# A change to a kernel

A Trainium2 kernel in raw Bass. Each change is traced through the code before it is run; then its result is given, and at the end why.

## The inputs

From the reference program:

~~~python
kernel_name = 'mk_gnn_resnorm_d4_gnn_r32_0a8a3d'
~~~

The reference program's inputs, by name, type and shape:

~~~text
x: float32 [3125, 256]
src: int32 [50000]
dst: int32 [50000]
edge_attr_10: float32 [50000, 10]
edge_attr_4: float32 [50000, 4]
L0_gnn_w_in: float32 [256, 256]
L0_gnn_b_in: float32 [256]
L0_gnn_ln1_g: float32 [2, 256]
L0_gnn_ln1_b: float32 [2, 256]
L0_gnn_ln2_g: float32 [2, 256]
L0_gnn_ln2_b: float32 [2, 256]
L0_gnn_wq: float32 [2, 256, 256]
L0_gnn_bq: float32 [2, 256]
L0_gnn_wk: float32 [2, 256, 256]
L0_gnn_bk: float32 [2, 256]
L0_gnn_wv: float32 [2, 256, 256]
L0_gnn_bv: float32 [2, 256]
L0_gnn_wo: float32 [2, 256, 256]
L0_gnn_bo: float32 [2, 256]
L0_gnn_w1: float32 [2, 256, 1024]
L0_gnn_b1: float32 [2, 1024]
L0_gnn_w2: float32 [2, 1024, 256]
L0_gnn_b2: float32 [2, 256]
L1_gnn_W: float32 [256, 64]
L1_gnn_Wl: float32 [4, 64]
L1_gnn_Wr: float32 [4, 64]
L1_gnn_b: float32 [64]
L2_gnn_W1: float32 [256, 256]
L2_gnn_b1: float32 [256]
L2_gnn_W2: float32 [256, 256]
L2_gnn_b2: float32 [256]
L2_gnn_a: float32 [1]
L3_gnn_w_00_0: float32 [64, 64]
L3_gnn_w_11_0: float32 [64, 64]
L3_gnn_w_01_1: float32 [64, 64]
L3_gnn_w_10_1: float32 [64, 64]
L3_gnn_fc_w1: float32 [10, 64]
L3_gnn_fc_w2: float32 [64, 1]
~~~

## The kernel

This version passes the check below. Parts that the changes do not touch are left out, as marked.

~~~python
import numpy as np
import concourse.bass as bass
# ... lines 3 to 8 stand in the diff
NN = 3125
NE = 50000
W = 25
NP = W * 128
C = 391
T = 416
G = T // 4
SB = 26
L = SB * 128
# ... lines 18 to 20 left out
class Queue:
    def __init__(self, nc, eng, name):
        self.eng = eng
        self.sem = nc.alloc_semaphore("done_" + name)
        self.n = 0
        self.seen = {}
    def wait(self, *marks):
        for m in marks:
            if m is None:
                continue
            sem, v = m
            k = id(sem)
            if self.seen.get(k, 0) < v:
                self.eng.wait_ge(sem, v)
                self.seen[k] = v
    def mark(self, ins):
        ins.then_inc(self.sem, 1)
        self.n += 1
        return (self.sem, self.n)
class Slot:
    def __init__(self, nc, name):
        self.sem = nc.alloc_semaphore(name)
        self.n = 0
    def mark(self, ins):
        ins.then_inc(self.sem, 16)
        self.n += 16
        return (self.sem, self.n)
def program(nc, a, out, dbg=None, stop=99):
    v = Queue(nc, nc.vector, "dve")
    s = Queue(nc, nc.scalar, "act")
    p = Queue(nc, nc.tensor, "pe")
    g = Queue(nc, nc.gpsimd, "pool")
    y = Queue(nc, nc.sync, "sp")
    V, S, P, GP, SY = nc.vector, nc.scalar, nc.tensor, nc.gpsimd, nc.sync
# ... lines 55 to 65 stand in the diff
        ap = arena[:, o:o + n]
        if len(dims) == 1:
            return ap
        names = "abcd"[:len(dims)]
        return ap.rearrange("p (%s) -> p %s" % (" ".join(names), " ".join(names)),
                            **{names[i]: dims[i] for i in range(len(dims))})
    o_pa = take(T * 8)
    o_pb = take(T * 2)
    o_misc = take(4 * T + 1280)
    o_B = take(L + 8)
    o_S = take(T * 16)
    o_acc = take(W * 272)
# ... lines 78 to 87 stand in the diff
    mo = [o_misc]
    def misc(*dims, dt=F):
        ap = view(mo[0], *dims)
        mo[0] += int(np.prod(dims))
        assert mo[0] <= o_misc + 4 * T + 1280
        return ap if dt == F else ap.bitcast(dt)
    wd_i = misc(T, dt=I)
    ws_i = misc(T, dt=I)
    isrc = misc(T, dt=I)
    idst = misc(T, dt=I)
    ident = misc(128)
    iota = misc(128)
    ones = misc(128)
    tri = misc(128)
    sh_f = misc(128)
    sh_b = misc(128)
    g0 = misc(1)
    g1 = misc(1)
# ... lines 106 to 119 stand in the diff
    g.mark(GP.memset(ones, 1.0))
    g.mark(GP.memset(tri, 1.0))
    g.mark(GP.memset(sh_f, 0.0))
    g.mark(GP.memset(sh_b, 0.0))
    g.mark(GP.memset(g0, 0.0))
    m = g.mark(GP.memset(g1, 0.0))
    g.wait(m)
    def sel(t, base, mult, op, fill, pat=[[-1, 128]]):
        return g.mark(GP.affine_select(out=t, in_=t, compare_op=op, fill=fill, base=base,
                                       pattern=pat, channel_multiplier=mult))
    sel(ident, 0, 1, ALU.not_equal, 1.0)
# ... lines 131 to 135 left out
    m_i = g.mark(GP.iota(iota.bitcast(I), [[1, 128]], base=0, channel_multiplier=0))
    tstart = view(o_S, T)
    g.mark(GP.iota(tstart.bitcast(I), [[128, T]], base=0, channel_multiplier=0))
    m_i = g.mark(GP.iota(pcol.bitcast(I), [[0, 1]], base=0, channel_multiplier=1))
    v.wait(m_i)
# ... lines 141 to 146 stand in the diff
    OHB = view(big, 25, C)
    FS = view(big + 9776, 25, C)
    assert big + 2 * 9776 <= o_w
    kf = view(o_w, C)
# ... lines 151 to 154 left out
    PW = view(o_ring, C, 8)
# ... lines 156 to 167 left out
    if dbg is not None:
        v.wait(v.mark(V.memset(PB, 0.0)))
    m0 = v.mark(V.memset(srci, NP))
    m1 = v.mark(V.memset(dsti, NP))
    m2 = v.mark(V.memset(PW, 0.0))
    y.wait(m2)
    for (dst_t, nm) in ((srci, "src"), (dsti, "dst")):
        ldc.mark(SY.dma_start(dst_t[0:127, :], a[nm][0:127 * C].rearrange("(p c) -> p c", c=C)))
        ml = ldc.mark(SY.dma_start(dst_t[127:128, 0:NE - 127 * C],
# ... lines 177 to 180 left out
    ldc.mark(SY.dma_start(at4[0:127], a["edge_attr_4"][0:127 * C, :].rearrange("(p c) k -> p c k", c=C)))
    fc1 = view(o_B + 2400, 64)
    fc2 = view(o_B + 2470, 1)
    ldc.mark(SY.dma_start(fc1[0:10, :], a["L3_gnn_fc_w1"]))
    ldc.mark(SY.dma_start(fc2[0:64, :], a["L3_gnn_fc_w2"]))
    ldc.mark(SY.dma_start(a_bc, a["L2_gnn_a"].rearrange("(o k) -> o k", o=1).to_broadcast([128, 1])))
    m_ld = ldc.mark(SY.dma_start(at4[127:128, 0:NE - 127 * C, :],
                                 a["edge_attr_4"][127 * C:NE, :].rearrange("(o c) k -> o c k", o=1)))
    emb = [view(o_acc + i * 512, 512) for i in range(4)]
# ... lines 190 to 197 left out
    for i in range(NC4 + 1):
        if i < NC4:
# ... lines 200 to 211 left out
            m_silu[i] = s.mark(S.activation(hid[i % 2][0:64, 0:w4], bank[i % 2][0:64, 0:w4], ACT.Silu,
                                            scale=float(np.float32(1) / np.float32(np.sqrt(10.0)))))
# ... lines 214 to 228 left out
    m_pw = v.mark(V.tensor_tensor(PW[:, :, 2:6], at4, rr.unsqueeze(2).to_broadcast([128, C, 4]), ALU.mult))
    m_pw = v.mark(V.memset(PW[:, :, 7:8], 1.0))
    def buckets(field_int, nb, b0, dense_base, padded):
# ... lines 232 to 240 left out
        mc = v.mark(V.tensor_tensor(cnt[:, 1:nb], lastF[:, 1:nb], lastF[:, 0:nb - 1], ALU.subtract))
        p.wait(mc)
# ... lines 243 to 260 left out
        v.wait(v.mark(V.tensor_tensor(off[:, 1:nb], off[:, 1:nb], lastF[:, 0:nb - 1], ALU.subtract)))
        v.wait(v.mark(V.tensor_scalar(off[:, 0:nb], off[:, 0:nb], -1.0, None, ALU.add)))
        fb = FS[:, 0:nb, :]
        v.wait(v.mark(V.tensor_tensor(fb, fb, off[:, 0:nb].unsqueeze(2).to_broadcast([128, nb, C]), ALU.add)))
        v.wait(v.mark(V.tensor_tensor(fb, fb, OHB[:, 0:nb, :], ALU.mult)))
        v.wait(v.mark(V.tensor_reduce(t1, fb.rearrange("p b c -> p c b"), AX, ALU.add)))
# ... lines 267 to 270 left out
    def scatter(targets, rows, words, src_tile, m_pos, m_src):
        g.wait(m_pos, m_src)
        for c in range(C):
            k = c % KS
            if sct[k].n:
                g.wait((sct[k].sem, sct[k].n))
# ... lines 277 to 279 left out
        return [(sct[k].sem, sct[k].n) for k in range(KS)]
# ... lines 281 to 292 left out
    def reload(targets, ncol, words, dst, marks):
        y.wait(*marks)
        n = ncol * words
        parts = [view(o_acc + k * 3328, n) for k in range(KS)]
        y.wait((v.sem, v.n))
# ... lines 298 to 301 left out
        mm = v.mark(V.tensor_tensor(parts[2], parts[2], parts[3], ALU.add))
        v.wait(mm)
        mm = v.mark(V.tensor_tensor(dst, parts[0], parts[2], ALU.add))
# ... lines 305 to 313 left out
    def padded_rows():
# ... lines 315 to 319 left out
        v.wait(v.mark(V.scalar_tensor_tensor(posf, t1, float(T), posf, ALU.mult, ALU.add)))
        v.wait(v.mark(V.tensor_scalar(kf, kf, float(W), 1e6, ALU.is_ge, ALU.mult)))
        v.wait(v.mark(V.tensor_tensor(posf, posf, kf, ALU.add)))
        return v.mark(V.tensor_copy(posi, posf))
    def windows(wi):
        wide = view(o_acc, T, 24)
        v.wait(v.mark(V.tensor_tensor(wide, tstart.unsqueeze(2).to_broadcast([128, T, 24]),
                                      base[:, 1:25].unsqueeze(1).to_broadcast([128, T, 24]), ALU.is_ge)))
        v.wait(v.mark(V.tensor_reduce(wi, wide, AX, ALU.add)))
# ... lines 329 to 344 left out
    marks = scatter(tg1, R1, 8, PW, mpos, m_pw)
# ... lines 346 to 359 left out
    mm = reload(tg1, C, 8, PW.rearrange("p c k -> p (c k)"), marks)
# ... lines 361 to 372 left out
    v.wait(v.mark(V.tensor_scalar(T4[:, :, 3], T4[:, :, 2], -PADKEY, PADKEY, ALU.mult, ALU.add)))
    v.wait(v.mark(V.tensor_tensor(T4[:, :, 1], T4[:, :, 1], T4[:, :, 3], ALU.add)))
    v.wait(v.mark(V.scalar_tensor_tensor(PB[:, :, 1], wf_s, -128.0, T4[:, :, 1], ALU.mult, ALU.add)))
# ... lines 376 to 378 left out
    v.wait(v.mark(V.tensor_scalar(PA[:, :, 7], PA[:, :, 7], -PADKEY, PADKEY, ALU.mult, ALU.add)))
# ... lines 380 to 385 left out
    bank_rd = [None] * 8
    def to_scan(src, dst, m_src):
        p.wait(m_src)
        last = None
        for q in range(0, SB, 4):
            n = min(4, SB - q)
            bk = (q // 4) % 4
            p.wait(bank_rd[bk])
            for k in range(n):
                mm = P.matmul(bank[bk][:, k * 128:(k + 1) * 128],
                              src[:, (q + k) * 128:(q + k + 1) * 128],
                              ident, start=True, stop=True)
# ... lines 398 to 400 left out
    def from_scan(src, m_src, use):
        p.wait(m_src)
        for j in range(SB):
            bk = j % 4
            p.wait(bank_rd[bk])
            mt = p.mark(P.matmul(bank[bk][:, 0:128], src[:, j * 128:(j + 1) * 128], ident, start=True, stop=True))
# ... lines 407 to 415 left out
    v.wait(v.mark(V.tensor_scalar(B[:, 0:L], B[:, 0:L], NEG, None, ALU.mult)))
# ... lines 417 to 426 left out
    def put_flag(j, ps, mt):
        v.wait(mt)
# ... lines 429 to 438 left out
    p.wait((v.sem, v.n))
# ... lines 440 to 444 left out
    def segment_max(SP, FB, BB, m_in):
        v.wait(m_in)
        for back in (False, True):
            dst = BB if back else FB
            st = B[:, 1:L + 1][:, ::-1] if back else B[:, 0:L]
            sp = SP[:, ::-1] if back else SP
            dv = dst[:, ::-1] if back else dst
            v.wait(v.mark(V.tensor_tensor_scan(dv, st, sp, NEG, ALU.add, ALU.max)))
            end = dst[:, 0:1] if back else dst[:, L - 1:L]
            p.wait((v.sem, v.n))
# ... lines 455 to 469 left out
            p.wait((v.sem, v.n))
# ... lines 471 to 473 left out
            v.wait(v.mark(V.tensor_tensor_scan(dv, st, sp, ccol, ALU.add, ALU.max)))
# ... lines 475 to 478 left out
    def all_done(*qs):
        return [(q.sem, q.n) for q in qs]
    def fence(*qs):
        ms = all_done(v, s, p, g)
        for q in qs:
            q.wait(*[m for m in ms if m[0] is not q.sem or q is not p])
    def load_w(ap, src):
        return wl.mark(SY.dma_start(ap, src))
    MS = view(o_sm + 256 + 520, 2 * W)
    RS = view(o_sm + 256 + 580, W)
    EP = view(o_sm + 256 + 610, 1)
    m_ep = v.mark(V.memset(EP, 1e-5))
    ST = view(o_sm + 960, 6 * W)
    def ln_stats(X):
# ... lines 493 to 499 left out
        ms = s.mark(S.activation(RS, MS.rearrange("p (w k) -> p w k", k=2)[:, :, 1], ACT.Sqrt, bias=EP))
        v.wait(m, ms)
# ... lines 502 to 504 left out
    def normed(dst, src, w):
        return V.tensor_scalar(dst, src, MS[:, 2 * w:2 * w + 1], RS[:, w:w + 1], ALU.subtract, ALU.mult)
    XN = view(o_ring, 2, 256)
    XT = view(o_ring + 512, 2, 512)
    OUTB = view(o_ring + 1536, 2, 768)
    def transposed(n, get, after, gb=None):
        done = [None] * n
        cp = [None] * n
        def first(w):
            ap, m = get(w)
            p.wait(m, bank_rd[w % 2])
            for k in range(2):
                mm = P.matmul(bank[w % 2][:, k * 128:(k + 1) * 128], ap[:, k * 128:(k + 1) * 128], ident,
                              start=True, stop=True)
            mt = p.mark(mm)
            s.wait(mt)
            if w >= 2:
                s.wait(done[w - 2])
            for k in range(2):
                o = XT[:, w % 2, k * 128:(k + 1) * 128]
                i = bank[w % 2][:, k * 128:(k + 1) * 128]
                if gb is None:
                    cp[w] = s.mark(S.activation(o, i, ACT.Copy))
                else:
                    cp[w] = s.mark(S.activation(o, i, ACT.Identity, scale=gb[0][:, k:k + 1], bias=gb[1][:, k:k + 1]))
            bank_rd[w % 2] = cp[w]
            return mt
# ... lines 532 to 538 left out
    def proj(xt, wt, cols, bk):
        for k in range(2):
            mm = P.matmul(bank[bk][:, 0:cols], xt[:, k * 128:(k + 1) * 128], wt[:, k, :], start=(k == 0), stop=(k == 1))
        return mm
    def rows_bc(ap1, n):
        return ap1.rearrange("(o n) -> o n", o=1).to_broadcast([128, n])
    def kview(ap):
        return ap.rearrange("(k p) n -> p k n", p=128)
# ... lines 547 to 596 stand in the diff
        if k not in regs:
            regs[k] = [q.eng.alloc_register(f"w{j}_{len(regs)}") for j in range(4)]
# ... lines 599 to 605 stand in the diff
                v.wait(marks[k])
                if add.last:
                    v.wait(add.last)
                d = ACC[:, bass.ds(ws[k], 1), 0:width]
                add.last = v.mark(V.tensor_tensor(d, d, bank[bks[k]][:, 0:width].unsqueeze(1), ALU.add))
                bank_rd[bks[k]] = add.last
        add.last = None
        return add
# ... lines 614 to 620 stand in the diff
        y.wait(m)
        xs.mark(SY.dma_start(dst[:, 0:24, :], a["x"][0:3072, :].rearrange("(w p) f -> p w f", p=128)))
        return xs.mark(SY.dma_start(dst[0:NN - 3072, 24, :], a["x"][3072:NN, :]))
    if dbg is not None and stop == 0:
        dd = Slot(nc, "dbg")
        y.wait(*all_done(v, s, p))
        for nm, ap in (("PA", view(o_pa, T * 8)), ("PB", view(o_pb, T * 2)), ("B", view(o_B, L + 1)),
                       ("wd", wd_i.bitcast(F)), ("ws", ws_i.bitcast(F)), ("idst", idst.bitcast(F)), ("locd", locd)):
            m = dd.mark(SY.dma_start(dbg[nm], ap))
# ... lines 630 to 632 left out
    fence(y, v, s, p)
# ... lines 634 to 637 left out
    XX = view(o_acc, W, 256)
# ... lines 639 to 643 left out
        mm = p.mark(proj(xt, w_in, 256, 2 + w % 2))
# ... lines 645 to 647 left out
    transposed(W, lambda w: (XX[:, w, :], mx), aft)
# ... lines 649 to 653 left out
    wo = WM[:, 2320:2832].rearrange("p (k n) -> p k n", k=2)
    bo = WM[:, 2832:3088]
    w1 = WM[:, 0:2048].rearrange("p (k n) -> p k n", k=2)
    w2 = WM[:, 3328:5376].rearrange("p (k n) -> p k n", k=8)
# ... lines 658 to 663 stand in the diff
        load_w(wk, kview(a["L0_gnn_wk"][l]))
        load_w(wv, kview(a["L0_gnn_wv"][l]))
        load_w(bq, rows_bc(a["L0_gnn_bq"][l], 256))
        load_w(bk_, rows_bc(a["L0_gnn_bk"][l], 256))
# ... lines 668 to 684 left out
        def get(w):
            if w >= 2:
                v.wait(mts[w - 2])
            m = v.mark(normed(XN[:, w % 2, :], H[:, w, :], w))
            return XN[:, w % 2, :], m
        def aft(w, xt, m):
            o = OUTB[:, w % 2, :]
            p.wait(m)
            for k, (wt, bb) in enumerate(((wq, bq), (wk, bk_), (wv, bv))):
                bk = 2 + (3 * w + k) % 6
                p.wait(bank_rd[bk])
                mm = p.mark(proj(xt, wt, 256, bk))
                v.wait(mm)
                if k == 0:
# ... lines 699 to 708 stand in the diff
            st_out[w % 2] = tbs.mark(SY.dma_start(VT[w * 128:(w + 1) * 128, :], o[:, 512:768]))
            return mm
        if l == 0:
            tbl = [Slot(nc, "tb0"), Slot(nc, "tb1")]
        n_t, n_d = {}, {}
        done = [None] * W
        cp = [None] * W
        for w in range(W + 1):
            if w < W:
                ap, m = get(w)
                p.wait(m, bank_rd[w % 2])
                for k in range(2):
                    mm = P.matmul(bank[w % 2][:, k * 128:(k + 1) * 128], ap[:, k * 128:(k + 1) * 128], ident,
# ... lines 722 to 726 left out
                for k in range(2):
                    cp[w] = s.mark(S.activation(XT[:, w % 2, k * 128:(k + 1) * 128],
                                                bank[w % 2][:, k * 128:(k + 1) * 128], ACT.Identity,
                                                scale=gb[:, 0, k:k + 1], bias=gb[:, 1, k:k + 1]))
                bank_rd[w % 2] = cp[w]
            if w >= 1:
# ... lines 733 to 759 stand in the diff
        SPs, FB, BB = view(o_acc, L), view(o_acc + L, L), view(o_q, L)
        mm = to_scan(view(o_q, L), SPs, mm)
        v.wait(*all_done(p))
        mm = segment_max(SPs, FB, BB, mm)
        def put_m(j, ps, mt):
            v.wait(mt)
            d = SC.rearrange("p (b j) k -> p j b k", j=SB)[:, j]
            pv = ps.rearrange("p (b h) -> p b h", h=8)
            v.mark(V.tensor_tensor(d[:, :, 0:8], d[:, :, 0:8], pv, ALU.subtract))
            return v.mark(V.tensor_tensor(d[:, :, 8:16], d[:, :, 8:16], pv, ALU.subtract))
        from_scan(FB, mm, put_m)
        s.wait(bank_rd[0], bank_rd[1], bank_rd[2], bank_rd[3])
        me = s.mark(S.activation(SC, SC, ACT.Exp))
        v.wait(me)
        v.mark(V.tensor_tensor(SC[:, :, 8:16], SC[:, :, 8:16], FL.unsqueeze(2).to_broadcast([128, T, 8]), ALU.mult))
        m_acc0 = v.mark(V.memset(ACC, 0.0))
# ... lines 776 to 805 stand in the diff
        AG = XN
        rz = view(o_sm + 1112, 8)
        lv = {}
        def ldv(w):
            if w >= 4:
                y.wait(cons[w - 4])
            lv[w] = vb_s[w % 4].mark(SY.dma_start(VB[:, w % 4, :], VT[w * 128:(w + 1) * 128, :]))
# ... lines 813 to 817 left out
        done = [None] * W
        cp = [None] * W
        for w in range(W + 1):
            if w < W:
                if w + 3 < W:
# ... lines 823 to 828 left out
                v.mark(V.tensor_tensor(rz, ACC[:, w, 256:264], ACC[:, w, 264:272], ALU.add))
                ma = v.mark(V.tensor_tensor(ag.rearrange(hd, d=32), VB[:, w % 4, :].rearrange(hd, d=32),
                                            ACC[:, w, 264:272].unsqueeze(2).to_broadcast([128, 8, 32]), ALU.mult))
                cons[w] = ma
                v.wait(ma)
                v.mark(V.tensor_tensor(ag, ag, ACC[:, w, 0:256], ALU.add))
                v.wait(v.mark(V.tensor_scalar(rz, rz, 1e-30, None, ALU.max)))
                v.wait(v.mark(V.reciprocal(rz, rz)))
                m = v.mark(V.tensor_tensor(ag.rearrange(hd, d=32), ag.rearrange(hd, d=32),
                                           rz.unsqueeze(2).to_broadcast([128, 8, 32]), ALU.mult))
                v.wait(m)
                p.wait(m, bank_rd[w % 2])
                for k in range(2):
                    mm = P.matmul(bank[w % 2][:, k * 128:(k + 1) * 128], ag[:, k * 128:(k + 1) * 128], ident,
# ... lines 843 to 848 left out
            if w >= 1:
# ... lines 850 to 854 left out
                v.wait((v.sem, v.n))
                bank_rd[2 + u % 2] = v.mark(V.tensor_tensor(H[:, u, :], H[:, u, :], bank[2 + u % 2][:, 0:256], ALU.add))
        v.wait((v.sem, v.n))
# ... lines 858 to 862 left out
        HT = view(o_acc + 2048, 8, 512)
# ... lines 864 to 866 left out
        for gr in range(7):
            ws_ = list(range(gr * 4, min(gr * 4 + 4, W)))
            n = len(ws_) * 128
            for w in ws_:
# ... lines 871 to 873 left out
                bk = w % 2
                p.wait(m, bank_rd[bk])
# ... lines 876 to 880 left out
                for k in range(2):
                    mc = s.mark(S.activation(XT4[:, gr % 2, k, (w % 4) * 128:(w % 4) * 128 + 128],
                                             bank[bk][:, k * 128:(k + 1) * 128], ACT.Identity,
                                             scale=gb[:, 2, k:k + 1], bias=gb[:, 3, k:k + 1]))
                bank_rd[bk] = mc
            p.wait(mc)
            mh = []
            for j in range(8):
                bk = 2 + j % 4
                p.wait(bank_rd[bk])
# ... lines 891 to 894 left out
                mc = s.mark(S.activation(HT[:, j, 0:n], bank[bk][:, 0:n], ACT.Gelu, bias=b1c[:, j:j + 1]))
                bank_rd[bk] = mc
                mh.append(mc)
            for w in ws_:
                bk = 6 + w % 2
                p.wait(bank_rd[bk])
# ... lines 901 to 908 left out
        v.wait((v.sem, v.n))
# ... lines 910 to 921 left out
    def dump(ap, m):
        dd = Slot(nc, "dbgx")
        y.wait(*all_done(v, s, p), m)
        y.wait(dd.mark(SY.dma_start(dbg["H"].rearrange("(w p) f -> p w f", p=128), ap)))
# ... lines 926 to 928 left out
    fence(y, s, p, v)
# ... lines 930 to 939 left out
    EL = view(o_q, W, 4)
    X1 = view(o_q + 128, 4, 72)
    X1c = view(o_q + 512, 4, 128)
    mz = v.mark(V.memset(X1, 0.0))
    st4 = [Slot(nc, f"x1s{k}") for k in range(4)]
    st_m = [None] * 4
    m_h = (v.sem, v.n)
    x1t_rd = {}
    def aft(w, xt, m):
# ... lines 949 to 951 left out
        for k in range(2):
            mm = P.matmul(bkk[0:64, 128:256], W1_[:, k, :], xt[:, k * 128:(k + 1) * 128], start=(k == 0), stop=(k == 1))
        mm = p.mark(mm)
# ... lines 955 to 957 left out
        mc = s.mark(S.activation(X1c[0:64, w % 4, :], bkk[0:64, 128:256], ACT.Copy))
        p.wait(mc, bank_rd[4 + w % 2])
        x1t_rd[w] = p.mark(P.matmul(bank[4 + w % 2][:, 0:8], X1c[0:64, w % 4, :], wlr[0:64, :], start=True, stop=True))
        v.wait(mz, st_m[w % 4], x1t_rd[w])
        bank_rd[2 + w % 2] = v.mark(V.tensor_copy(X1[:, w % 4, 0:64], bkk[:, 0:64]))
        v.mark(V.tensor_copy(X1[:, w % 4, 64:68], bank[4 + w % 2][:, 4:8]))
        bank_rd[4 + w % 2] = v.mark(V.tensor_copy(EL[:, w, :], bank[4 + w % 2][:, 0:4]))
        y.wait(bank_rd[4 + w % 2])
        st_m[w % 4] = st4[w % 4].mark(SY.dma_start(X1T[w * 128:(w + 1) * 128, :], X1[:, w % 4, :]))
        return mm
    transposed(W, lambda w: (H[:, w, :], m_h), aft)
    v.wait(v.mark(V.memset(ACC, 0.0)))
# ... lines 970 to 1021 stand in the diff
    rs4 = view(o_sm + 1112, 4)
    ex_m = {}
    for w in range(W):
        t = TA[:, w % 4, :]
        v.wait(v.mark(V.tensor_scalar(rs4, ACC[:, w, 256:260], 1e-12, None, ALU.max)))
        v.wait(v.mark(V.reciprocal(rs4, rs4)))
        av = ACC[:, w, 0:256].rearrange(hd, d=64)
        v.wait(v.mark(V.tensor_tensor(av, av, rs4.unsqueeze(2).to_broadcast([128, 4, 64]), ALU.mult)))
        v.wait(v.mark(V.tensor_tensor(av, av, b_1.unsqueeze(1).to_broadcast([128, 4, 64]), ALU.add)))
        m = v.mark(V.tensor_scalar(t, ACC[:, w, 0:256], 0.0, None, ALU.min))
        s.wait(m)
        me = s.mark(S.activation(t, t, ACT.Exp))
        v.mark(V.scalar_tensor_tensor(H[:, w, :], ACC[:, w, 0:256], 0.0, H[:, w, :], ALU.max, ALU.add))
        v.wait(me, (v.sem, v.n))
        v.mark(V.scalar_tensor_tensor(H[:, w, :], t, -1.0, H[:, w, :], ALU.add, ALU.add))
    v.wait((v.sem, v.n))
    norm_all(H)
    if dbg is not None and stop == 2:
        dump(H, None)
        return
    fence(y, s, p, v)
    WA = WM[:, 0:512].rearrange("p (k n) -> p k n", k=2)
    WB = WM[:, 512:1024].rearrange("p (k n) -> p k n", k=2)
    b1_, b2_ = WM[:, 1024:1280], WM[:, 1280:1536]
    load_w(WA, kview(a["L2_gnn_W1"]))
    load_w(WB, kview(a["L2_gnn_W2"]))
    load_w(b1_, rows_bc(a["L2_gnn_b1"], 256))
# ... lines 1049 to 1055 stand in the diff
    def to_table(dst, src, wt):
        m_h = (v.sem, v.n)
# ... lines 1058 to 1065 stand in the diff
        transposed(W, lambda w: (src[:, w, :], m_h), aft)
    def hop(table, idx, loc, wi):
        v.wait(v.mark(V.memset(ACC, 0.0)))
# ... lines 1069 to 1090 stand in the diff
        v.wait(v.mark(V.tensor_tensor(ACC[:, :, 0:256], ACC[:, :, 0:256],
                                      ACC[:, :, 256:257].to_broadcast([128, W, 256]), ALU.mult)))
    def prelu(dst, src, tmp):
        v.wait(v.mark(V.tensor_scalar(tmp, src, 0.0, a_bc, ALU.min, ALU.mult)))
        v.wait(v.mark(V.scalar_tensor_tensor(dst, src, 0.0, tmp, ALU.max, ALU.add)))
# ... lines 1096 to 1103 stand in the diff
        v.wait(v.mark(V.tensor_tensor(HX, ACC[:, :, 0:256], bb.unsqueeze(1).to_broadcast([128, W, 256]), ALU.add)))
        if r == 1:
            v.wait(v.mark(V.tensor_tensor(HX, HX, H, ALU.add)))
        prelu(HX, HX, view(o_q, W, 256))
    v.wait(v.mark(V.tensor_tensor(H, H, HX, ALU.add)))
    norm_all(H)
    if dbg is not None and stop == 3:
        dump(H, None)
        return
    fence(y, s, p, v)
# ... lines 1114 to 1120 left out
    mw3 = v.mark(V.tensor_scalar(W1c[0:64, 64:128], W1c[0:64, 64:128], float(1.0 / np.sqrt(3.0)), None, ALU.mult))
    p.wait(m_w, mw3)
    XT3 = view(o_ring, 2, 512)
# ... lines 1124 to 1128 left out
    for w in range(W + 1):
        if w < W:
            p.wait((v.sem, v.n) if w == 0 else None, bank_rd[w % 2])
            for k in range(4):
                src = H[:, w, 0:64] if k == 0 else H[:, w, 64:256].rearrange("p (i m) -> p m i", m=3)[:, k - 1]
                mm = P.matmul(bank[w % 2][0:64, k * 128:(k + 1) * 128], src, ident, start=True, stop=True)
            s.wait(p.mark(mm), x_rd.get(w - 2))
            cp[w] = bank_rd[w % 2] = s.mark(S.activation(XT3[0:64, w % 2, :], bank[w % 2][0:64, :], ACT.Copy))
        if w >= 1:
            u = w - 1
            bk = 2 + u % 2
            p.wait(cp[u], bank_rd[bk])
            for k in range(4):
                mm = P.matmul(bank[bk][:, k * 128:(k + 1) * 128], XT3[0:64, u % 2, k * 128:(k + 1) * 128],
# ... lines 1143 to 1145 left out
            bank_rd[bk] = v.mark(V.tensor_copy(YB[:, u % 4, :], bank[bk][:, :]))
            y.wait(bank_rd[bk])
            y_m[u % 4] = yss[u % 4].mark(SY.dma_start(YT[u * 128:(u + 1) * 128, :], YB[:, u % 4, :]))
    v.wait(v.mark(V.memset(ACC, 0.0)))
    fence(p, s, v, g)
    g.wait(*y_m)
    add = accumulate(256, wd_i)
# ... lines 1153 to 1164 stand in the diff
            ma = s.mark(S.activation(MSG[:, j, k, :].rearrange("p (m o) -> p m o", m=4), r[:, :, 0, :], ACT.Copy,
                                     scale=cc[:, 0:1]))
            c3 = cc[:, 1:4].unsqueeze(2).to_broadcast([128, 3, 64])
# ... lines 1168 to 1174 stand in the diff
            p.wait(bank_rd[bks[k]])
            o_ = oh[:, k * 128:(k + 1) * 128]
            P.matmul(bank[bks[k]][:, 0:256], o_, MSG[:, j, k, :], start=True, stop=False, skip_group_check=True)
            P.matmul(bank[bks[k]][:, 64:256], o_, T1[:, j, k, :], start=False, stop=False, skip_group_check=True)
            for m_ in range(3):
                mm = P.matmul(bank[bks[k]][:, 0:64], o_, T2[:, j, k, m_ * 64:(m_ + 1) * 64], start=False, stop=(m_ == 2),
# ... lines 1181 to 1192 stand in the diff
        hv = H[:, w, 64:256].rearrange("p (o m) -> p o m", m=3)
        v.mark(V.tensor_tensor(hv, hv, ACC[:, w, 64:256].rearrange("p (m o) -> p o m", m=3), ALU.add))
    v.wait((v.sem, v.n))
    m = norm_all(H)
    y.wait(m)
    fin = Slot(nc, "fin")
    fin.mark(SY.dma_start(out[0:3072, :].rearrange("(w p) f -> p w f", p=128), H[:, 0:24, :]))
    m = fin.mark(SY.dma_start(out[3072:NN, :], H[0:NN - 3072, 24, :]))
    y.wait(m)
def kernel(**inputs):
# ... lines 1203 to 1214 left out
    out = nc.dram_tensor("out_0", [NN, 256], F, kind="ExternalOutput").ap()
# ... lines 1216 to 1218 left out
~~~

## The check

Each version is built for the chip and then run in the instruction-level simulator with its race detector on. The run must end, and the outputs must be finite and agree with the reference within bounds. A version can fail by a data race, a semaphore race, a deadlock, NaN or inf, wrong values, a read of memory that it has not written, or a refusal by the build. The simulator fills memory that was never written with NaN and refuses most reads of bytes that still belong to an earlier tile. The race detector takes semaphore waits and drains, with what follows from them, as order. Queue order serves between TensorE's matmuls and transposes, except in the row-tile case below; on another engine it does not order a compute instruction's write after an earlier compute instruction's read, whatever the distance. It also counts as data races, when nothing orders them, two engines on one PSUM bank and 32-partition quadrant, reads included; two matmuls from different row tiles of one tiling mode into one bank and quadrant; and two Pool instructions in which different Q7 cores both read or both write the same 16 partitions, the cores being counted from each operand's start partition. A wait on an engine's compute instruction covers its earlier compute instructions. Most reads of SBUF or PSUM bytes last written under another tensor's name are refused, padding included.

## Change 1, to the kernel above

~~~diff
--- before.py
+++ after.py
@@ -3,6 +3,7 @@
 from concourse import mybir
 F = mybir.dt.float32
 I = mybir.dt.int32
+BF = mybir.dt.bfloat16
 ALU = mybir.AluOpType
 ACT = mybir.ActivationFunctionType
 AX = mybir.AxisListType.X
@@ -55,11 +56,11 @@
     def dram(name, shape, dt=F):
         return nc.dram_tensor(name, shape, dt, kind="Internal").ap()
     top = [0]
-    arena = nc.alloc_sbuf_tensor("arena", [128, 52600], F)
+    arena = nc.alloc_sbuf_tensor("arena", [128, 53200], F)
     def take(n):
         o = top[0]
         top[0] += (n + 7) // 8 * 8
-        assert top[0] <= 52600, top[0]
+        assert top[0] <= 53200, top[0]
         return o
     def view(o, *dims):
         n = int(np.prod(dims))
@@ -78,10 +79,10 @@
     o_h = take(W * 256)
     o_q = take(W * 264)
     o_w = take(5640)
-    o_ring = take(16 * 256)
-    o_wv = take(2 * 1024)
+    o_ring = take(16 * 260)
+    o_wv = take(2 * 4 * 272)
     o_oh = take(3 * 512)
-    o_oht = take(2 * 512)
+    o_oht = take(3 * 256)
     o_sm = take(1200)
     PA = view(o_pa, T, 8)
     PB = view(o_pb, T, 2)
@@ -106,14 +107,16 @@
     a_bc = misc(1)
     pcol = misc(1)
     locd = misc(T)
+    ident16 = misc(64, dt=BF)
     B = view(o_B, L + 1)
     SC = view(o_S, T, 16)
     ACC = view(o_acc, W, 272)
     H = view(o_h, W, 256)
     QT = view(o_q, W, 264)
-    WV = view(o_wv, 2, 1024)
+    WV = view(o_wv, 2, 4 * 272)
     OH = view(o_oh, 3, 512)
-    OHT = view(o_oht, 2, 512)
+    OHT = view(o_oht, 3, 256).bitcast(BF)
+    OHB16 = view(o_oh, 3, 512)[:, :, 0:256].bitcast(BF)
     bank = [nc.alloc_psum_tensor(f"bank{i}", [128, 512], F) for i in range(8)]
     pre = Slot(nc, "pre")
     m = g.mark(GP.memset(ident, 0.0))
@@ -141,6 +144,7 @@
     v.mark(V.tensor_copy(iota, iota.bitcast(I)))
     v.mark(V.tensor_copy(tstart, tstart.bitcast(I)))
     m_const = v.mark(V.tensor_copy(pcol, pcol.bitcast(I)))
+    v.mark(V.tensor_copy(ident16, ident))
     m_g = m_i
     o_key = take(0)
     big = o_acc
@@ -547,50 +551,60 @@
     def col(ap1, k):
         return ap1.rearrange("(k p) -> p k", p=128)
     gs = [Slot(nc, f"gs{i}") for i in range(16)]
-    def edge_loop(table, width, idx, loc, wi, ring_o, ngrp, stageB, expand, need_oht):
+    def edge_loop(table, width, idx, loc, ring_o, ngrp, stages, lag, transposed_oh):
         ring = view(ring_o, ngrp, 4, width)
-        rd_rows = {}
-        rd_oh = {}
-        rd_oht = {}
-        mg, moh, moht = {}, {}, {}
+        st = {}
+        nst = len(stages)
         def gather(i):
+            st[i] = d = {"rows": ring[:, i % ngrp], "oh": OH[:, i % 3, :], "oht": OHT[:, i % 3, :]}
             if i >= ngrp:
-                g.wait(*rd_rows[i - ngrp])
-            ms = []
+                g.wait(*st[i - ngrp]["rows_read"])
+            d["g"] = []
             for k in range(4):
                 sl = (i % ngrp) * 4 + k
-                ms.append(gs[sl].mark(GP.indirect_dma_start(
+                d["g"].append(gs[sl].mark(GP.indirect_dma_start(
                     out=ring[:, i % ngrp, k, :], out_offset=None, in_=table,
                     in_offset=bass.IndirectOffsetOnAxis(ap=idx[:, 4 * i + k:4 * i + k + 1], axis=0))))
-            mg[i] = ms
         def onehot(i):
+            d = st[i]
             if i >= 3:
-                v.wait(*rd_oh[i - 3])
-            moh[i] = v.mark(V.tensor_tensor(
-                OH[:, i % 3, :].rearrange("p (k n) -> p k n", k=4),
+                v.wait(*st[i - 3]["oh_read"])
+            o = (OHB16 if transposed_oh is True else OH)[:, i % 3, :]
+            d["moh"] = v.mark(V.tensor_tensor(
+                o.rearrange("p (k n) -> p k n", k=4),
                 loc[:, 4 * i:4 * i + 4].unsqueeze(2).to_broadcast([128, 4, 128]),
                 iota.unsqueeze(1).to_broadcast([128, 4, 128]), ALU.is_equal))
-            if need_oht:
-                p.wait(moh[i], bank_rd[i % 2])
-                for k in range(4):
-                    mm = P.matmul(bank[i % 2][:, k * 128:(k + 1) * 128], OH[:, i % 3, k * 128:(k + 1) * 128],
-                                  ident, start=True, stop=True)
-                mt = p.mark(mm)
-                s.wait(mt)
-                if i >= 2:
-                    s.wait(*rd_oht[i - 2])
-                moht[i] = bank_rd[i % 2] = s.mark(S.activation(OHT[:, i % 2, :], bank[i % 2][:, :], ACT.Copy))
-        ahead = ngrp - 1
-        for i in range(min(ahead, G)):
+        def transpose(i):
+            d = st[i]
+            p.wait(d["moh"], bank_rd[i % 2])
+            src, idn = (OHB16, ident16) if transposed_oh is True else (OH, ident)
+            for k in range(4):
+                mm = P.matmul(bank[i % 2][:, k * 128:(k + 1) * 128], src[:, i % 3, k * 128:(k + 1) * 128],
+                              idn, start=True, stop=True)
+            mt = p.mark(mm)
+            d["oh_read"] = [mt]
+            s.wait(mt)
+            if i >= 3:
+                s.wait(*st[i - 3]["oht_read"])
+            d["moht"] = bank_rd[i % 2] = s.mark(S.activation(OHT[:, i % 3, :], bank[i % 2][:, :], ACT.Copy))
+        for i in range(min(ngrp, G)):
             gather(i)
-        onehot(0)
-        for i in range(G):
-            if i + 1 < G:
-                onehot(i + 1)
-            a_, b_, c_ = stageB(i, ring[:, i % ngrp], OH[:, i % 3, :], OHT[:, i % 2, :], mg[i], moh[i], moht.get(i))
-            rd_rows[i], rd_oh[i], rd_oht[i] = a_, b_, c_
-            if i + ahead < G:
-                gather(i + ahead)
+        nx = 2 if transposed_oh else 1
+        for i in range(nx):
+            onehot(i)
+        if transposed_oh:
+            transpose(0)
+        for it in range(G + nst - 1):
+            if transposed_oh and it + 1 < G:
+                transpose(it + 1)
+            for k in range(nst):
+                if 0 <= it - k < G:
+                    stages[k](it - k, st[it - k])
+            if it + nx < G:
+                onehot(it + nx)
+            j = it - lag + ngrp
+            if ngrp <= j < G:
+                gather(j)
     regs = {}
     def win(q, wi, i):
         k = id(q)
@@ -599,7 +613,8 @@
         q.eng.reg_load(regs[k], wi[0:1, 4 * i:4 * i + 4])
         return [q.eng.snap(r, min_val=0, max_val=W - 1) for r in regs[k]]
     def accumulate(width, wi):
-        def add(i, marks, bks):
+        def add(i, d):
+            marks, bks = d["ms"], d["bks"]
             ws = win(v, wi, i)
             res = []
             for k in range(4):
@@ -614,7 +629,7 @@
     KT, VT = dram("KT", [NP, 256]), dram("VT", [NP, 256])
     X1T = dram("X1T", [NP, 72])
     XA = dram("XA", [NP, 256])
-    MT = [dram(f"MT{i}", [NP, 256]) for i in range(4)]
+    MT = [dram(f"MT{i}", [NP, 260]) for i in range(4)]
     YT = dram("YT", [NP, 512])
     def load_x(dst):
         m = v.mark(V.memset(dst[:, 24, :], 0.0))
@@ -658,6 +673,9 @@
     b1c = WM[:, 3088:3096]
     b2 = WM[:, 3096:3352 - 24] if False else WM[:, 5376:5632]
     scale = 1.0 / np.sqrt(32.0)
+    Q3 = view(o_q, W, 2, 132).bitcast(BF)
+    QL = view(o_acc, W, 132).bitcast(BF)
+    QW = view(o_wv, 264)
     for l in range(2):
         fence(y, v, s, p)
         load_w(wq, kview(a["L0_gnn_wq"][l]))
@@ -699,10 +717,15 @@
                     v.wait(st_out[w % 2])
                 bank_rd[bk] = v.mark(V.tensor_tensor(o[:, k * 256:(k + 1) * 256], bank[bk][:, 0:256], bb, ALU.add))
             v.wait(bank_rd[bk])
-            mq = v.mark(V.tensor_scalar(QT[:, w, 0:256], o[:, 0:256], float(scale), None, ALU.mult))
+            mq = v.mark(V.tensor_scalar(QW[:, 0:256], o[:, 0:256], float(scale), None, ALU.mult))
             v.wait(mq)
-            v.wait(v.mark(V.tensor_tensor(o[:, 0:256], QT[:, w, 0:256], o[:, 256:512], ALU.mult)))
-            ml = v.mark(V.tensor_reduce(QT[:, w, 256:264], o[:, 0:256].rearrange("p (h d) -> p h d", d=32), AX, ALU.add))
+            v.wait(v.mark(V.tensor_tensor(o[:, 0:256], QW[:, 0:256], o[:, 256:512], ALU.mult)))
+            ml = v.mark(V.tensor_reduce(QW[:, 256:264], o[:, 0:256].rearrange("p (h d) -> p h d", d=32), AX, ALU.add))
+            v.wait(ml)
+            v.wait(v.mark(V.tensor_copy(Q3[:, w, 0, :], QW)))
+            v.wait(v.mark(V.tensor_tensor(QW, QW, Q3[:, w, 0, :], ALU.subtract)))
+            v.wait(v.mark(V.tensor_copy(Q3[:, w, 1, :], QW)))
+            v.wait(v.mark(V.tensor_tensor(QL[:, w, :], QW, Q3[:, w, 1, :], ALU.subtract)))
             y.wait(ml)
             tbs = tbl[w % 2]
             tbs.mark(SY.dma_start(KT[w * 128:(w + 1) * 128, :], o[:, 256:512]))
@@ -733,27 +756,36 @@
                 done[w - 1] = aft(w - 1, XT[:, (w - 1) % 2, :], cp[w - 1])
         fence(v, s, p, g)
         g.wait(st_out[0], st_out[1])
-        rd_ps = {}
         WV4 = [WV[:, j, :].rearrange("p (k f) -> p k f", k=4) for j in range(2)]
-        def scores(i, rows, oh, oht, mg, moh, moht):
+        def expand(i, d):
             ws = win(p, wd_i, i)
-            ms = []
+            d["ms"] = []
+            d["bks"] = [2 + (4 * i + k) % 6 for k in range(4)]
             for k in range(4):
-                p.wait(moht, bank_rd[4 + k])
-                ms.append(p.mark(P.matmul(bank[4 + k][:, 0:264], oht[:, k * 128:(k + 1) * 128],
-                                          QT[:, bass.ds(ws[k], 1), :], start=True, stop=True)))
+                bk = d["bks"][k]
+                p.wait(d["moht"], bank_rd[bk])
+                lhs = d["oht"][:, k * 128:(k + 1) * 128]
+                P.matmul(bank[bk][:, 0:264], lhs, Q3[:, bass.ds(ws[k], 1), 0, :], start=True, stop=False)
+                P.matmul(bank[bk][:, 0:264], lhs, Q3[:, bass.ds(ws[k], 1), 1, :], start=False, stop=False)
+                d["ms"].append(p.mark(P.matmul(bank[bk][:, 0:264], lhs, QL[:, bass.ds(ws[k], 1), :],
+                                               start=False, stop=True)))
+            d["oht_read"] = [d["ms"][3]]
+        def scores(i, d):
             tmp = WV4[i % 2]
-            mv = []
             for k in range(4):
-                v.wait(ms[k], mg[k])
-                mv.append(v.mark(V.tensor_tensor(tmp[:, k, :], rows[:, k, :], bank[4 + k][:, 0:256], ALU.mult)))
-                s.wait(ms[k], mv[k])
-                bank_rd[4 + k] = s.mark(S.activation(SC[:, 4 * i + k, 8:16], bank[4 + k][:, 256:264], ACT.Copy))
-            v.wait(mv[3])
+                bk = d["bks"][k]
+                v.wait(d["ms"][k], d["g"][k])
+                mv = v.mark(V.tensor_tensor(tmp[:, k, 0:256], d["rows"][:, k, :], bank[bk][:, 0:256], ALU.mult))
+                s.wait(d["ms"][k], mv)
+                bank_rd[bk] = s.mark(S.activation(SC[:, 4 * i + k, 8:16], bank[bk][:, 256:264], ACT.Copy))
+            d["rows_read"] = [mv]
+            v.wait(mv)
             v.mark(V.tensor_reduce(SC[:, 4 * i:4 * i + 4, 0:8],
-                                   tmp.rearrange("p k (h d) -> p k h d", d=32), AX, ALU.add))
-            return [mv[3]], [moht], [ms[3]]
-        edge_loop(KT, 256, isrc, locd, wd_i, o_ring, 4, scores, None, True)
+                                   tmp[:, :, 0:256].rearrange("p k (h d) -> p k h d", d=32), AX, ALU.add))
+        def both(i, d):
+            expand(i, d)
+            scores(i, d)
+        edge_loop(KT, 256, isrc, locd, o_ring, 4, [both], 0, True)
         SP8 = view(o_q, SB, 16, 8)
         fence(v, s, p)
         mm = v.mark(V.tensor_tensor(SP8, blocked(SC[:, :, 0:8]), blocked(SC[:, :, 8:16]), ALU.max))
@@ -776,30 +808,28 @@
         v.wait(m_acc0)
         fence(p, v, g)
         add = accumulate(272, wd_i)
-        def values(i, rows, oh, oht, mg, moh, moht):
+        def weigh(i, d):
             j = i % 2
             w_ = WV4[j]
-            v.wait(*mg, *( [rdwv[j]] if rdwv[j] else []))
-            mw = v.mark(V.tensor_tensor(w_.rearrange("p k (h d) -> p k h d", d=32),
-                                        rows.rearrange("p k (h d) -> p k h d", d=32),
+            v.wait(*d["g"], rdwv[j])
+            s.wait(rdwv[j])
+            mc = s.mark(S.activation(w_[:, :, 256:272], SC[:, 4 * i:4 * i + 4, :], ACT.Copy))
+            mw = v.mark(V.tensor_tensor(w_[:, :, 0:256].rearrange("p k (h d) -> p k h d", d=32),
+                                        d["rows"].rearrange("p k (h d) -> p k h d", d=32),
                                         SC[:, 4 * i:4 * i + 4, 0:8].unsqueeze(3).to_broadcast([128, 4, 8, 32]), ALU.mult))
-            p.wait(mw, moh)
-            ms = []
-            bks = [4 * (i % 2) + k for k in range(4)]
+            d["rows_read"] = [mw]
+            p.wait(mw, mc, d["moh"])
+            d["ms"] = []
+            d["bks"] = [4 * (i % 2) + k for k in range(4)]
             for k in range(4):
-                p.wait(bank_rd[bks[k]])
-                P.matmul(bank[bks[k]][:, 0:256], oh[:, k * 128:(k + 1) * 128], w_[:, k, :], start=True, stop=True)
-                ms.append(p.mark(P.matmul(bank[bks[k]][:, 256:272], oh[:, k * 128:(k + 1) * 128], SC[:, 4 * i + k, :],
-                                          start=True, stop=True)))
-            rdwv[j] = ms[3]
-            pend.append((i, ms, bks))
-            if len(pend) > 1:
-                add(*pend.pop(0))
-            return [mw], [ms[3]], []
+                bk = d["bks"][k]
+                p.wait(bank_rd[bk])
+                d["ms"].append(p.mark(P.matmul(bank[bk][:, 0:272], d["oh"][:, k * 128:(k + 1) * 128], w_[:, k, :],
+                                               start=True, stop=True)))
+            rdwv[j] = d["ms"][3]
+            d["oh_read"] = [rdwv[j]]
         rdwv = [None, None]
-        pend = []
-        edge_loop(VT, 256, isrc, locd, wd_i, o_ring, 4, values, None, False)
-        add(*pend.pop(0))
+        edge_loop(VT, 256, isrc, locd, o_ring, 4, [weigh, add], 0, False)
         fence(v, s, p, y)
         VB = view(o_q, 4, 256)
         vb_s = [Slot(nc, f"vb{l}{k}") for k in range(4)]
@@ -970,52 +1000,69 @@
     fence(p, s, v, g)
     g.wait(*st_m)
     locs = PB[:, :, 1]
-    E4 = view(o_q + 1100, 2, 16)
-    Z4 = view(o_q + 1140, 2, 16)
+    E4 = view(o_q + 1100, 3, 16)
+    Z4 = view(o_q + 1160, 3, 16)
+    EL3 = view(o_q + 1220, W, 6).bitcast(BF).rearrange("p w (c h) -> p w c h", c=3)
+    v.wait((v.sem, v.n))
+    v.wait(v.mark(V.tensor_copy(EL3[:, :, 0, :], EL)))
+    v.wait(v.mark(V.tensor_tensor(EL, EL, EL3[:, :, 0, :], ALU.subtract)))
+    v.wait(v.mark(V.tensor_copy(EL3[:, :, 1, :], EL)))
+    v.wait(v.mark(V.tensor_tensor(EL3[:, :, 2, :], EL, EL3[:, :, 1, :], ALU.subtract)))
+    p.wait((v.sem, v.n))
     add = accumulate(260, ws_i)
-    rdwv, rdz = [None, None], [None, None]
-    pend = []
-    def gat(i, rows, oh, oht, mg, moh, moht):
+    rdwv = [None, None]
+    rde = [None, None, None]
+    def logits(i, d):
         j = i % 2
         ws = win(p, ws_i, i)
-        p.wait(moht, bank_rd[2 + j])
+        p.wait(d["moht"], bank_rd[2 + j])
         for k in range(4):
-            mm = P.matmul(bank[2 + j][:, 4 * k:4 * k + 4], oht[:, k * 128:(k + 1) * 128], EL[:, bass.ds(ws[k], 1), :],
-                          start=True, stop=True)
+            for c in range(3):
+                mm = P.matmul(bank[2 + j][:, 4 * k:4 * k + 4], d["oht"][:, k * 128:(k + 1) * 128],
+                              EL3[:, bass.ds(ws[k], 1), c, :], start=(c == 0), stop=(c == 2))
         mel = p.mark(mm)
-        v.wait(mel, *mg, rdwv[j])
-        z, e = Z4[:, j, :], E4[:, j, :]
+        d["oht_read"] = [mel]
+        j3 = i % 3
+        v.wait(mel, *d["g"], rde[j3])
+        z, e = Z4[:, j3, :], E4[:, j3, :]
         z3 = z.rearrange("p (k h) -> p k h", h=4)
-        m = v.mark(V.tensor_tensor(z3, bank[2 + j][:, 0:16].rearrange("p (k h) -> p k h", h=4), rows[:, :, 64:68], ALU.add))
+        m = v.mark(V.tensor_tensor(z3, bank[2 + j][:, 0:16].rearrange("p (k h) -> p k h", h=4),
+                                   d["rows"][:, :, 64:68], ALU.add))
         bank_rd[2 + j] = m
         v.wait(m)
         m = v.mark(V.scalar_tensor_tensor(z, z, 0.2, z, ALU.mult, ALU.max))
-        s.wait(m, rdwv[j])
-        me = s.mark(S.activation(e, z, ACT.Exp))
-        v.wait(me)
-        w_ = WV[:, j, :].rearrange("p (k h d) -> p k h d", k=4, h=4)
-        mw = v.mark(V.tensor_tensor(w_[:, 0:4],
-                                    rows[:, :, 0:64].unsqueeze(2).to_broadcast([128, 4, 4, 64]),
-                                    e.rearrange("p (k h) -> p k h", h=4).unsqueeze(3).to_broadcast([128, 4, 4, 64]),
-                                    ALU.mult)) if False else None
+        s.wait(m, rde[j3])
+        d["me"] = s.mark(S.activation(e, z, ACT.Exp))
+    def weigh1(i, d):
+        j = i % 2
+        e = E4[:, i % 3, :]
+        w_ = WV[:, j, :].rearrange("p (k f) -> p k f", k=4)
+        v.wait(d["me"], rdwv[j])
+        s.wait(rdwv[j])
+        mc = s.mark(S.activation(w_[:, :, 256:260], e.rearrange("p (k h) -> p k h", h=4), ACT.Copy))
         for k in range(4):
-            mw = v.mark(V.tensor_tensor(w_[:, k], rows[:, k, 0:64].unsqueeze(1).to_broadcast([128, 4, 64]),
+            mw = v.mark(V.tensor_tensor(w_[:, k, 0:256].rearrange("p (h d) -> p h d", h=4),
+                                        d["rows"][:, k, 0:64].unsqueeze(1).to_broadcast([128, 4, 64]),
                                         e[:, 4 * k:4 * k + 4].unsqueeze(2).to_broadcast([128, 4, 64]), ALU.mult))
-        p.wait(mw, moh)
-        ms = []
-        bks = [4, 5, 6, 7]
-        if pend:
-            add(*pend.pop(0))
+        d["rows_read"] = [mw]
+        rde[i % 3] = mw
+        p.wait(mw, mc, d["moh"])
+        d["ms"] = []
+        d["bks"] = [4, 5, 6, 7]
         for k in range(4):
             p.wait(bank_rd[4 + k])
-            P.matmul(bank[4 + k][:, 0:256], oh[:, k * 128:(k + 1) * 128], WV[:, j, k * 256:(k + 1) * 256], start=True, stop=True)
-            ms.append(p.mark(P.matmul(bank[4 + k][:, 256:260], oh[:, k * 128:(k + 1) * 128], e[:, 4 * k:4 * k + 4],
-                                      start=True, stop=True)))
-        rdwv[j] = ms[3]
-        pend.append((i, ms, bks))
-        return [mw], [ms[3]], [mel]
-    edge_loop(X1T, 72, idst, locs, ws_i, o_ring, 4, gat, None, True)
-    add(*pend.pop(0))
+            d["ms"].append(p.mark(P.matmul(bank[4 + k][:, 0:260], d["oh"][:, k * 128:(k + 1) * 128], w_[:, k, 0:260],
+                                           start=True, stop=True)))
+        rdwv[j] = d["ms"][3]
+        d["oh_read"] = [rdwv[j]]
+    def add_first(i, d):
+        if i:
+            add(i - 1, d1[i - 1])
+        d1[i] = d
+        weigh1(i, d)
+    d1 = {}
+    edge_loop(X1T, 72, idst, locs, o_ring, 4, [logits, add_first], 1, "both")
+    add(G - 1, d1[G - 1])
     fence(v, s)
     hd = "p (h d) -> p h d"
     TA = view(o_ring, 4, 256)
@@ -1049,7 +1096,8 @@
     m_w = load_w(b2_, rows_bc(a["L2_gnn_b2"], 256))
     p.wait(m_w)
     v.wait(m_w)
-    ST8 = view(o_q, 8, 256)
+    ST8 = view(o_q, 8, 260)
+    mst = v.mark(V.memset(ST8, 1.0))
     sts = [Slot(nc, f"st{k}") for k in range(8)]
     st_m = [None] * 8
     HX = view(o_S, W, 256)
@@ -1058,8 +1106,8 @@
         def aft(w, xt, m):
             p.wait(m, bank_rd[2 + w % 2])
             mm = p.mark(proj(xt, wt, 256, 2 + w % 2))
-            v.wait(mm, st_m[w % 8])
-            bank_rd[2 + w % 2] = v.mark(V.tensor_copy(ST8[:, w % 8, :], bank[2 + w % 2][:, 0:256]))
+            v.wait(mm, mst, st_m[w % 8])
+            bank_rd[2 + w % 2] = v.mark(V.tensor_copy(ST8[:, w % 8, 0:256], bank[2 + w % 2][:, 0:256]))
             y.wait(bank_rd[2 + w % 2])
             st_m[w % 8] = sts[w % 8].mark(SY.dma_start(dst[w * 128:(w + 1) * 128, :], ST8[:, w % 8, :]))
             return mm
@@ -1069,22 +1117,17 @@
         fence(p, s, v, g)
         g.wait(*st_m)
         add = accumulate(257, wi)
-        pend = []
-        def body(i, rows, oh, oht, mg, moh, moht):
-            ms = []
-            bks = [4 * (i % 2) + k for k in range(4)]
-            p.wait(moh)
+        def body(i, d):
+            d["ms"] = []
+            d["bks"] = [4 * (i % 2) + k for k in range(4)]
+            p.wait(d["moh"])
             for k in range(4):
-                p.wait(bank_rd[bks[k]], mg[k])
-                P.matmul(bank[bks[k]][:, 0:256], oh[:, k * 128:(k + 1) * 128], rows[:, k, :], start=True, stop=True)
-                ms.append(p.mark(P.matmul(bank[bks[k]][:, 256:257], oh[:, k * 128:(k + 1) * 128], ones[:, 0:1],
-                                          start=True, stop=True)))
-            pend.append((i, ms, bks))
-            if len(pend) > 1:
-                add(*pend.pop(0))
-            return [ms[3]], [ms[3]], []
-        edge_loop(table, 256, idx, loc, wi, o_ring, 4, body, None, False)
-        add(*pend.pop(0))
+                bk = d["bks"][k]
+                p.wait(bank_rd[bk], d["g"][k])
+                d["ms"].append(p.mark(P.matmul(bank[bk][:, 0:257], d["oh"][:, k * 128:(k + 1) * 128],
+                                               d["rows"][:, k, 0:257], start=True, stop=True)))
+            d["rows_read"] = d["oh_read"] = [d["ms"][3]]
+        edge_loop(table, 260, idx, loc, o_ring, 4, [body, add], 0, False)
         v.wait((v.sem, v.n))
         v.wait(v.mark(V.tensor_scalar(ACC[:, :, 256:257], ACC[:, :, 256:257], 1.0, None, ALU.max)))
         v.wait(v.mark(V.reciprocal(ACC[:, :, 256:257], ACC[:, :, 256:257])))
@@ -1096,8 +1139,9 @@
     for r in range(2):
         to_table(MT[2 * r], H if r == 0 else HX, WA if r == 0 else WB)
         hop(MT[2 * r], isrc, locd, wd_i)
-        y.wait((v.sem, v.n))
-        st_m[0] = sts[0].mark(SY.dma_start(MT[2 * r + 1].rearrange("(w p) f -> p w f", p=128), ACC[:, :, 0:256]))
+        m = v.mark(V.memset(ACC[:, :, 256:260], 1.0))
+        y.wait(m)
+        st_m[0] = sts[0].mark(SY.dma_start(MT[2 * r + 1].rearrange("(w p) f -> p w f", p=128), ACC[:, :, 0:260]))
         v.wait(st_m[0])
         hop(MT[2 * r + 1], idst, locs, ws_i)
         bb = b1_ if r == 0 else b2_
@@ -1153,12 +1197,12 @@
     MSG = view(o_S, 2, 4, 256)
     T1 = view(o_S + 2048, 2, 4, 192)
     T2 = view(o_S + 3584, 2, 4, 192)
-    pend = []
     rdm = [None, None]
-    def tp(i, rows, oh, oht, mg, moh, moht):
+    def tp(i, d):
         j = i % 2
-        v.wait(*mg, rdm[j])
-        s.wait(*mg, rdm[j])
+        rows, oh = d["rows"], d["oh"]
+        v.wait(*d["g"], rdm[j])
+        s.wait(*d["g"], rdm[j])
         for k in range(4):
             r = rows[:, k, :].rearrange("p (m t o) -> p m t o", m=4, t=2)
             cc = PA[:, 4 * i + k, 2:6]
@@ -1168,7 +1212,7 @@
             v.mark(V.tensor_tensor(T1[:, j, k, :].rearrange("p (m o) -> p m o", m=3),
                                    r[:, 0:1, 1, :].to_broadcast([128, 3, 64]), c3, ALU.mult))
             mv = v.mark(V.tensor_tensor(T2[:, j, k, :].rearrange("p (m o) -> p m o", m=3), r[:, 1:4, 1, :], c3, ALU.mult))
-        p.wait(ma, mv, moh)
+        p.wait(ma, mv, d["moh"])
         ms = []
         bks = [4 * (i % 2) + k for k in range(4)]
         for k in range(4):
@@ -1181,12 +1225,9 @@
                               skip_group_check=True)
             ms.append(p.mark(mm))
         rdm[j] = ms[3]
-        pend.append((i, ms, bks))
-        if len(pend) > 1:
-            add(*pend.pop(0))
-        return [ma, mv], [ms[3]], []
-    edge_loop(YT, 512, isrc, locd, wd_i, o_q, 3, tp, None, False)
-    add(*pend.pop(0))
+        d["ms"], d["bks"] = ms, bks
+        d["rows_read"], d["oh_read"] = [ma, mv], [ms[3]]
+    edge_loop(YT, 512, isrc, locd, o_q, 3, [tp, add], 0, False)
     v.wait((v.sem, v.n))
     for w in range(W):
         v.mark(V.tensor_tensor(H[:, w, 0:64], H[:, w, 0:64], ACC[:, w, 0:64], ALU.add))
~~~

### Trace

**Step 1, the hunks in order.**
- BF dtype; arena 52600 → 53200 words.
- `o_ring` 4160, `o_wv` 2176, `o_oht` 768 words; `ident16` in misc; WV, OHT (bf16, 3 slots) and OHB16 views; `v.mark(V.tensor_copy(ident16, ident))`.
- `edge_loop`: state dict `st`, stages, lag, `transpose`, OHT slots i % 3, all `ngrp` gathers issued up front; `add(i, d)`.
- MT tables 260 wide.
- Q3, QL, QW: the query is split in three bf16 parts.
- `expand`/`scores`: banks 2 to 7.
- `weigh`: an ACT copy of SC into WV columns 256:272, then one matmul per k.
- Edge phase 2: EL3, E4 and Z4 with 3 slots, `logits`, `weigh1`, `add_first`.
- ST8 260 wide with ones; `hop` uses 257 columns.
- Hop result stored 260 wide.
- `tp` moved to the dict form.

**Step 2, space.** The takes are 3328+832+2944+3336+6656+6800+6400+6600+5640+4160+2176+1536+768+1200 = 52376 words, under the assert of 53200. The arena is 53200 × 4 = 212800 bytes per partition. The Trainium skill's SBUF page gives about 208 KiB usable, so the arena nearly fills it. Misc: 4T, then 6·128 + 2 + 2 + 416 + 64 = 1252, within 1280. Both fit by the printed numbers.

**Step 3, `ident16`.** `ident` is made by Pool before the last iota; `v.wait(m_i)` on that iota covers it. `misc(64, dt=BF)` gives 128 bf16 columns, so `ident16` is a full identity. Closed.

**Step 4, `edge_loop` by hand, ngrp 4, one stage, transposed.** Before the loop: gathers 0 to 3, onehots 0 and 1, transpose 0. it=0: transpose(1), stage(0), onehot(2), gather(4) waiting on `rows_read` of 0, which the stage has set. it=1: onehot(3) waits on `st[0]["oh_read"]`, set in `transpose(0)`. transpose(3) at it=2 needs `oht_read` of 0, set at it=0. it=50: transpose(51), stage(50), onehot(52), gather(54) after rows 50. it=103: no transpose or gather. With lag 1, gather(it+3) at the end of trip `it` waits on rows it-1, set in that trip by `weigh1`; onehot(it+2) finds its dict entry from trip it-1. Each `gs` semaphore has one DMA in flight, because the consumer waits for it before the mark that frees the slot. All keys exist when read.

**Step 5, Q3, QL and QW.** Q3 is 25·2·132 = 6600 words, exactly `o_q`. QL takes 3300 words of `o_acc`, whose next printed writer, `to_scan` into SPs, follows `fence(v, s, p)`. Each split step stands in `v.wait(v.mark(...))`, so QW of the next w is not written before QL's subtraction has finished. `fence(v, s, p, g)` puts PE after it. Both matmul operands are bf16, and the one-hot times three parts restores nearly 24 bits in fp32 PSUM.

**Step 6, `scores` banks.** i=0 uses 2,3,4,5; i=1 uses 6,7,2,3; transposes use 0 and 1. Does V's read meet ACT's read of one bank? `s.wait(d["ms"][k], mv)` orders them, and `p.wait(d["moht"], bank_rd[bk])` holds the next write until ACT is done. `start=True` falls only on the first of three matmuls. For tmp, the reduce of trip i is covered by `v.wait(mv)` of trip i+1 before trip i+2 writes the slot.

**Step 7, `weigh`, new ACT read of SC.** Before the loop: `me = s.mark(S.activation(SC, SC, ACT.Exp))`, `v.wait(me)`, then V multiplies `SC[:, :, 8:16]` by FL in place, then `m_acc0`, `v.wait(m_acc0)` and `fence(p, v, g)`. That fence makes PE, V and Pool wait; `s` is not among its arguments. Previously this loop gave ACT nothing, and V and PE were the readers of SC.

Now trip 0 issues `s.wait(rdwv[j])` followed by `mc = s.mark(S.activation(w_[:, :, 256:272], SC[:, 4 * i:4 * i + 4, :], ACT.Copy))`. `rdwv = [None, None]`, and `wait` skips None. Does another ACT wait lie between? `edge_loop` is called with `transposed_oh` False, so `transpose` and its `s.wait(mt)` never run; `gather` waits on Pool and `onehot` on V. The last ACT wait before that is `s.wait(bank_rd[0], bank_rd[1], bank_rd[2], bank_rd[3])`, ahead of the Exp, and reaches only V's `put_m` work.

**Step 8, following it.** On ACT, `mc` of trip 0 stands directly behind the Exp. V's multiply waits for the Exp and rewrites `SC[:, 0:416, 8:16]`. The copy reads `SC[:, 0:4, 8:16]`, and neither waits for the other. Trip 1 reads `SC[:, 4:8, :]` with `rdwv[1]` also None. Trip 2 waits on `ms[3]` of trip 0, which follows `mw` and so the multiply; from there order holds. So two trips in each layer are unordered against a write from another engine. The Trainium skill's overview states that engines run in parallel unless a semaphore stands between them. The same trips read columns 0:8 straight behind ACT's own Exp without a wait.

**Step 9, `logits` and `weigh1`.** E4 slot j3 is rewritten after `rde[j3]` for V's reads; ACT's own copy of i-3 is covered through PE, `add(i-3)` on V and then `m`. `mc(0)` reads what `me(0)` wrote with only moht(2) and me(1) between them on ACT and no covering wait; this is a lesser doubt in a later phase. EL3 is followed by `p.wait((v.sem, v.n))`.

**Step 10, hop and `tp`.** ST8 is set to 1.0 and `mst` waited on, so column 256 counts edges. ACC 256:260 is set to 1.0 before the store, and `y.wait(m)` covers it. `tp` waits on both V and ACT sides and returns both marks. Nothing found.

**Step 11, weighing.** No build refusal or missing key was found ahead of layer 0's value loop. The race of steps 7 and 8 does not depend on timing, since no semaphore path exists from V's multiply to ACT's first copy. The forecast is a data race on SC, met in layer 0 before any doubt of step 9.

Verdict before the run: it fails with a data race (chance of passing: 4 in 100).

### Result

The version failed with a data race.

~~~text
RaceCondition: Single-core race (core 0)
READ(arena) without proper synchronization with prior op WRITE(arena) which is Activation instruction #734, but this READ is only synchronized with Activation instructions through #733.
Prior Instruction I-24880 : ACT Activation wait:S[done_dve]>=1511 out=[dt.float32@arena_set+10440:[[53200, 128], [1, 6656]]] in=[dt.float32@arena_set+10440:[[53200, 128], [1, 6656]], 0, 1, 0] func=ActivationFunctionType.Exp  update:S[done_act]++1
Current Instruction I-24943 : ACT Activation out=[dt.float32@arena_set+46952:[[53200, 128], [272, 4], [1, 16]]] in=[dt.float32@arena_set+10440:[[53200, 128], [1, 64]], 0, 1, 0] func=ActivationFunctionType.Copy  update:S[done_act]++1
~~~

## Trying a fix

Steps 7 and 8 found it: the write is the Exp, done_act 734; the first value copy has no wait. ACT must wait for the Exp and V's rescaling. Step 9's `mc` needs `me`. `prelu` also overwrites the ones in `ST8`, so each `to_table` must restore them.

~~~diff
--- before.py
+++ after.py
@@ -807,5 +807,5 @@
         m_acc0 = v.mark(V.memset(ACC, 0.0))
         v.wait(m_acc0)
-        fence(p, v, g)
+        fence(p, v, g, s)
         add = accumulate(272, wd_i)
         def weigh(i, d):
@@ -1039,5 +1039,5 @@
         w_ = WV[:, j, :].rearrange("p (k f) -> p k f", k=4)
         v.wait(d["me"], rdwv[j])
-        s.wait(rdwv[j])
+        s.wait(d["me"], rdwv[j])
         mc = s.mark(S.activation(w_[:, :, 256:260], e.rearrange("p (k h) -> p k h", h=4), ACT.Copy))
         for k in range(4):
@@ -1098,9 +1098,9 @@
     v.wait(m_w)
     ST8 = view(o_q, 8, 260)
-    mst = v.mark(V.memset(ST8, 1.0))
     sts = [Slot(nc, f"st{k}") for k in range(8)]
     st_m = [None] * 8
     HX = view(o_S, W, 256)
     def to_table(dst, src, wt):
+        mst = v.mark(V.memset(ST8, 1.0))
         m_h = (v.sem, v.n)
         def aft(w, xt, m):
~~~

`fence(p, v, g, s)` makes ACT wait for its Exp, V's multiply and `m_acc0`, all issued already, so no cycle arises. `me` is likewise issued a trip before `mc`. The memset in `to_table` follows waited `prelu` steps and precedes the copies through `mst`, so column 256 counts edges in both rounds. No space is added. What remains is risk in phases the run never reached, chiefly left-out lines and numeric bounds. Chance of passing: 84 in 100.

The patched version passed the check.

The run bears out the cause for SC: the reported race is gone and the version passes in the simulator; it was not run on a chip. The patch cures it. `fence(p, v, g, s)` also holds ACT for PE and the memset of ACC, and the memset of `ST8` rewrites all 2080 words where four columns per slot would do. No run tested the `me` wait or that memset alone.

## Why change 1 failed

The deciding rule is the check's: off TensorE, only waits, drains and what follows from them order compute instructions. Before the change the same fence was enough, because only V and PE read SC in that loop: V had waited on `me`, and PE was fenced against V, ACT and Pool.

On a chip the Exp-to-copy pair alone is unclear, since the Trainium skill's VectorE page measured stale same-engine reads mainly on that engine. The same omission lets the copy take `SC[:, :, 8:16]` before V's multiply lands, and a chip would likely get unmasked weights (not run).

The trace in hindsight. The forecast was right. Steps 7 and 8 decided it. They put V's multiply first and named the reported pair only in passing, as "directly behind the Exp" and "straight behind ACT's own Exp without a wait".

Step 10 is false for round 1 in "so column 256 counts edges" and "Nothing found". `ST8` is set once, but round 0 ends with `prelu(HX, HX, view(o_q, W, 256))`, whose tmp covers 6400 words at `o_q`, over all 2080 of `ST8`. Round 1 then stores other values in columns 256:260, likely wrong values (not run). The patched version repeats the memset inside `to_table`.

Step 9's "lesser doubt" is a real gap of the same kind, though no run shows it. The patched version has `s.wait(d["me"], rdwv[j])`.

To carry over. When a loop gives an engine its first read of a buffer, check that waits, direct or through other engines, order the read after every earlier writer, this engine's own instructions included (queue order serves on TensorE, except across row tiles). Where the first-trip marks are None, they give no order: it must come from another wait or an explicit drain, as it does for SC from the fence ahead of the loop in the patched version. When constant columns are set once in shared arena words, check every later view of those words up to the last use.
